# A change to a kernel

A Trainium2 kernel in Tile for eight cores. Each change is traced through the code before it is run; then its result is given, and at the end why.

## The inputs

From the reference program:

~~~python
kernel_name = 'mk_decoder_postln_d1_seqx_r8_e80d7c'
~~~

The reference program's inputs, by name, type and shape, before any split over the cores:

~~~text
x: bfloat16 [8, 256, 128]
ctx_1024: bfloat16 [8, 256, 128]
L0_attn_ln_scale: bfloat16 [128]
L0_attn_ln_bias: bfloat16 [128]
L0_attn_qkv_kernel: bfloat16 [128, 3, 1024]
L0_attn_out_kernel: bfloat16 [1024, 128]
L0_xattn_Wq: bfloat16 [128, 128]
L0_xattn_Wk: bfloat16 [128, 128]
L0_xattn_Wv: bfloat16 [128, 128]
L0_xattn_gru_wih: bfloat16 [384, 128]
L0_xattn_gru_whh: bfloat16 [384, 128]
L0_xattn_gru_bih: bfloat16 [384]
L0_xattn_gru_bhh: bfloat16 [384]
L0_xattn_slot_norm_w: bfloat16 [128]
L0_xattn_input_norm_w: bfloat16 [128]
L0_ffn_w_g: bfloat16 [128, 8]
L0_ffn_c_fc: bfloat16 [8, 128, 512]
L0_ffn_c_proj: bfloat16 [8, 512, 128]
~~~

## The kernel

This version passes the check below.

~~~python
from contextlib import ExitStack
import ml_dtypes
import numpy as np
from concourse import bass, mybir
from concourse.replica_groups import get_cc_xor_peer_info
BF = mybir.dt.bfloat16
F32 = mybir.dt.float32
FR = mybir.dt.float32r
U32 = mybir.dt.uint32
A = mybir.AluOpType
ACT = mybir.ActivationFunctionType
X = mybir.AxisListType.X
SH = ("core_a", "core_b", "hbm")
def input_shard_spec():
    return {"x": (None, SH, None), "ctx_1024": (SH, None, None)}
def _consts():
    q = np.arange(128)
    grp = (q % 32) // 8
    s = q % 8
    k = np.arange(32)
    ml = np.zeros((128, 128), np.float32)
    mr = np.zeros((128, 32), np.float32)
    for b in range(4):
        ml[b] = grp == b
        mr[b] = np.where(k // 8 == b, 0.0, -1e10)
    for a in range(8):
        ml[4 + a] = s == a
        mr[4 + a] = np.where(k % 8 <= a, 0.0, -1e10)
    mr = np.tile(np.repeat(mr, 8, axis=1), (1, 2))
    key = 2 * (q % 64) + q // 64
    strict = (key[:, None] < key[None, :]).astype(np.float32)
    brow = np.zeros((128, 128), np.float32)
    brow[:2] = 1.0
    e = np.zeros((128, 2), np.float32)
    e[0] = np.float32(ml_dtypes.bfloat16(1e-6))
    e[1] = np.float32(1e-6) - e[0]
    return np.concatenate([ml, mr, strict, brow, e], axis=1).astype(ml_dtypes.bfloat16)
def kernel(tc, ins, outs):
    nc = tc.nc
    out = outs[0]
    V, S, G, T = nc.vector, nc.scalar, nc.gpsimd, nc.tensor
    i = {k.replace("L0_", ""): v for k, v in ins.items()}
    ctab = nc.inline_tensor(_consts(), name="ctab")
    with tc.sbuf_pool(name="w", bufs=1) as wp, ExitStack() as es:
        pools = ExitStack()
        es.enter_context(pools)
        pp = pools.enter_context(tc.psum_pool(name="ps", bufs=4))
        pd = pools.enter_context(tc.psum_pool(name="pd", bufs=2))
        def sb(shape, dt, name):
            return wp.tile(shape, dt, name=name)
        def ps(name, dt=F32):
            return pp.tile([128, 512 if dt == F32 else 1024], dt, name=name, tag="ps")
        def ps2(name):
            return pd.tile([128, 2, 512], F32, name=name, tag="pd")
        sched = tc.manual_schedule(engines={mybir.EngineType.PE, mybir.EngineType.Activation, mybir.EngineType.DVE, mybir.EngineType.Pool})
        sched.__enter__()
        ARS, LNEXP, EXP, GELU = "abs_reciprocal_sqrt_and_small", "natural_log_exp_and_others", "exp_and_others", "gelu_and_others"
        S.preload_act_table_set(ARS)
        epst = sb([128, 3], F32, "epst")
        for n, v in enumerate((1e-6, 1e-5, 64e-5)):
            V.memset(epst[:, n:n + 1], v)
        xs = sb([128, 2, 128], BF, "xs")
        nc.sync.dma_start(out=xs[:], in_=i["x"].rearrange("s (p t) d -> (s p) t d", t=2))
        cb = sb([128, 898], BF, "cb")
        idn = sb([128, 128], BF, "idn")
        mL, mR = cb[:, 0:128], cb[:, 128:640]
        strict, brow, epsr = cb[:, 640:768], cb[:, 768:896], cb[:, 896:898]
        lnr = [sb([2, 128], BF, f"lnr{n}") for n in range(2)]
        lnv = sb([128, 4], F32, "lnv")
        def lnload(n, e=G):
            nm = ["attn_ln_scale", "attn_ln_bias", "xattn_slot_norm_w", "xattn_input_norm_w"][n]
            e.dma_start(out=lnr[n // 2][n % 2:n % 2 + 1, :], in_=i[nm].rearrange("(o p) -> o p", o=1))
        lnload(0)
        lnload(1, nc.sync)
        wqkv = sb([128, 3, 1024], BF, "wqkv")
        for n in range(3):
            if n == 2:
                nc.sync.dma_start(out=cb[:], in_=ctab[:, :])
            nc.sync.dma_start(out=wqkv[:, n], in_=i["attn_qkv_kernel"][:, n])
        ctx = sb([128, 2, 128], BF, "ctx")
        nc.sync.dma_start(out=ctx[:], in_=i["ctx_1024"].rearrange("o (p t) d -> (o p) t d", t=2))
        wo = sb([128, 8, 128], BF, "wo")
        nc.sync.dma_start(out=wo[:], in_=i["attn_out_kernel"].rearrange("(t p) d -> p t d", p=128))
        wi = sb([128, 6, 128], BF, "wi")
        nc.sync.dma_start(out=wi[:, 0:3], in_=i["xattn_gru_wih"].rearrange("(t p) d -> p t d", p=128))
        nc.sync.dma_start(out=wi[:, 3:6], in_=i["xattn_gru_whh"].rearrange("(t p) d -> p t d", p=128))
        fc = sb([128, 8, 512], BF, "fc")
        pj = sb([128, 8, 4, 128], BF, "pj")
        def ffn_load(h):
            S.dma_start(out=fc[:, 4 * h:4 * h + 4], in_=i["ffn_c_fc"][4 * h:4 * h + 4].rearrange("e d h -> d e h"))
            S.dma_start(out=pj[:, 4 * h:4 * h + 4].rearrange("p e t d -> p (e t) d"),
                        in_=i["ffn_c_proj"][4 * h:4 * h + 4].rearrange("e (t p) d -> p (e t) d", p=128))
        mhalf = sb([128, 2], F32, "mhalf")
        V.memset(mhalf[:], -0.5)
        V.memset(idn[:], 1.0)
        ones = sb([128, 512], BF, "ones")
        V.memset(ones[:], 1.0)
        brs = sb([1, 384], BF, "brs")
        bh = sb([128, 384], BF, "bh")
        V.memset(bh[:], 0.0)
        stepf = sb([8, 8], BF, "stepf")
        V.memset(stepf[:], 1.0)
        gA = sb([128, 8, 128], BF, "gA")
        gB = sb([64, 8, 256], BF, "gB")
        rhs2 = sb([8, 16], BF, "rhs2")
        V.memset(rhs2[:], 0.0)
        vw = sb([128, 2, 386], BF, "vw")
        V.memset(vw[:, :, 0:2], 1.0)
        pid = nc.vector.partition_id()
        G.affine_select(out=idn[:], in_=idn[:], pattern=[[1, 128]], compare_op=A.is_equal, fill=0.0, base=0, channel_multiplier=-1)
        iot = sb([128, 8], F32, "iot")
        G.iota(iot[:], pattern=[[1, 8]], base=0, channel_multiplier=0, allow_small_or_imprecise_dtypes=True)
        G.affine_select(out=stepf[:], in_=stepf[:], pattern=[[1, 8]], compare_op=A.is_gt, fill=0.0, base=0, channel_multiplier=-1)
        w3 = sb([128, 3, 128], BF, "w3")
        wg = sb([128, 8], BF, "wg")
        class LN:
            def __init__(self, src, name, eps, outt, lnexp=False):
                self.__dict__.update(src=src, name=name, eps=eps, outt=outt, lnexp=lnexp)
            def alloc(self):
                self.st = [sb([128, 6], F32, f"{self.name}st{t}") for t in range(2)]
                self.mv = sb([128, 2, 2], F32, f"{self.name}mv")
                self.ve = sb([128, 2], F32, f"{self.name}ve")
                self.r = sb([128, 2], F32, f"{self.name}r")
            def st1(self, t):
                V.bn_stats(out=self.st[t][:], in_=self.src[:, t])
            def ag(self, t):
                V.bn_aggr(out=self.mv[:, t], in_=self.st[t][:])
            def rstd(self):
                var = self.mv[:, :, 1]
                if self.lnexp:
                    S.activation(self.ve[:], var, ACT.Ln, bias=self.eps)
                    S.activation(self.r[:], self.ve[:], ACT.Exp, scale=-0.5)
                else:
                    S.activation(self.r[:], var, ACT.Abs_reciprocal_sqrt, bias=self.eps)
            def stats2(self):
                self.alloc()
                for f in (self.st1, self.ag):
                    for t in range(2):
                        f(t)
                self.rstd()
            def apply(self, t):
                V.tensor_scalar(self.outt[:, t], self.src[:, t], self.mv[:, t, 0:1], self.r[:, t:t + 1], op0=A.subtract, op1=A.mult)
        L = [ps2(f"L{hf}") for hf in range(2)]
        def heat(n, dst, c=512):
            for _ in range(n):
                T.matmul(dst[:, 0:c], lhsT=ones[:, 0:128], rhs=ones[:, 0:c], start=True, stop=True)
        heat(6, ps("warm"))
        xn = sb([128, 2, 128], BF, "xn")
        plv = ps("plv", BF)
        xT = sb([128, 2, 16, 8], BF, "xT")
        ln = LN(xs, "l0", epst[:, 0:1], xn)
        ln.stats2()
        S.preload_act_table_set(LNEXP)
        T.transpose(plv[:, 0:2], lnr[0][:], idn[0:2, 0:2])
        pv_ = []
        for t in range(2):
            ln.apply(t)
            p = ps(f"pxT{t}", BF)
            T.transpose(p[:, 0:128], xn[:, t], idn[:])
            pv_.append(p[:, 0:128].rearrange("p (s j) -> p j s", s=8))
        V.tensor_copy(lnv[:, 0:2], plv[:, 0:2])
        heat(2, L[0][:, 0])
        V.tensor_scalar(xT[:, 0], pv_[0], lnv[:, 0:1], lnv[:, 1:2], op0=A.mult, op1=A.add)
        S.activation(xT[:, 1], pv_[1], ACT.Identity, scale=lnv[:, 0:1], bias=lnv[:, 1:2])
        idr = sb([128, 128], FR, "idr")
        V.tensor_copy(idr[:], idn[:])
        epsf = sb([128, 2], F32, "epsf")
        V.tensor_copy(epsf[:], epsr)
        lnload(2)
        lnload(3)
        for n, nm in enumerate(["Wq", "Wk", "Wv"]):
            G.dma_start(out=w3[:, n], in_=i["xattn_" + nm][:, :])
        bih, bhh = i["xattn_gru_bih"], i["xattn_gru_bhh"]
        G.dma_start(out=brs[0:1, 0:384], in_=bih.rearrange("(o p) -> o p", o=1))
        G.dma_start(out=bh[0:1, :], in_=bhh.rearrange("(o p) -> o p", o=1))
        G.dma_start(out=wg[:], in_=i["ffn_w_g"][:, :])
        x1 = sb([128, 2, 128], BF, "x1")
        cnt_all = sb([8, 16], BF, "cnt_all")
        cnt = sb([1, 16], BF, "cnt")
        G.memset(gB[:], 0.0)
        before = sb([8, 1], BF, "before")
        cc = es.enter_context(tc.collective(replica_groups=[list(range(8))], shared_outs=[x1[:], cnt_all[:], gA[:], gB[:]], sems=4))
        r1, r2, r3, r4 = cc.sems
        xTf = xT[:].rearrange("p t j s -> p (t j s)")
        qT = sb([128, 8, 256], BF, "qT")
        kTa = sb([128, 8, 256], BF, "kTa")
        va = sb([128, 2, 1024], BF, "va")
        E = sb([128, 2, 2, 32, 8], BF, "E")
        En = sb([128, 2, 2, 32, 8], BF, "En")
        PT = sb([128, 2, 2, 8, 32], BF, "PT")
        nm = sb([128, 2, 2, 8], BF, "nm")
        sm = sb([128, 2, 2, 8], F32, "sm")
        rs = sb([128, 2, 2, 8], BF, "rs")
        def proj1(w, n, eng):
            p = ps("pqk")
            for m in range(2):
                T.matmul(p[:, m * 256:m * 256 + 256], lhsT=wqkv[:, w, (2 * n + m) * 128:(2 * n + m) * 128 + 128], rhs=xTf, start=True, stop=True)
            d = (qT, kTa)[w][:, 2 * n:2 * n + 2].rearrange("p a b -> p (a b)")
            if eng == "a":
                S.copy(d, p[:])
            else:
                V.tensor_copy(d, p[:])
        def linit(hf):
            for par in range(2):
                T.matmul(L[hf][:, par, 0:256], lhsT=mL, rhs=mR[:, 0:256], start=True, stop=False, skip_group_check=True)
        def proj_v(t, n):
            p = ps("pv")
            T.matmul(p[:], lhsT=xTf[:, t * 128:t * 128 + 128], rhs=wqkv[:, 2, n * 512:n * 512 + 512], start=True, stop=True)
            S.copy(va[:, t, n * 512:n * 512 + 512], p[:])
        def logits(hf):
            for h4 in range(4):
                for t in range(2):
                    for gq in range(4):
                        for par in range(2):
                            c = t * 128 + gq * 32
                            o = L[hf][32 * gq:32 * gq + 32, par, 0:256].rearrange("p (k u) -> p u k", u=8)
                            T.matmul(o[:, t * 4 + h4], lhsT=qT[64 * par:64 * par + 64, hf * 4 + h4, c:c + 32],
                                     rhs=kTa[64 * par:64 * par + 64, hf * 4 + h4, c:c + 32], start=False, stop=False,
                                     skip_group_check=True, tile_position=(64 * par, 32 * gq))
        def mx(hf):
            Lh = L[hf][:, :, 0:256]
            V.tensor_reduce(out=nm[:, hf], in_=Lh.rearrange("p a (k u) -> p a u k", u=8), axis=X, op=A.max, negate=True)
        def sub(hf):
            Lh = L[hf][:, :, 0:256]
            for par in range(2):
                T.matmul(Lh[:, par].rearrange("p (k u) -> p k u", u=8), lhsT=idn[:],
                         rhs=nm[:, hf, par].unsqueeze(1).to_broadcast([128, 32, 8]), start=False, stop=True, skip_group_check=True)
        def ex(hf):
            S.activation(E[:, hf].rearrange("p a k u -> p a (k u)"), L[hf][:, :, 0:256], ACT.Exp, scale=0.125)
        def nsum(hf):
            V.tensor_reduce(out=sm[:, hf], in_=E[:, hf].rearrange("p a k u -> p a u k"), axis=X, op=A.add)
        def norm(hf):
            with nc.allow_low_precision(reason="softmax weights are rounded to bf16"):
                V.reciprocal(rs[:, hf], sm[:, hf])
            for par in range(2):
                V.tensor_tensor(En[:, hf, par], E[:, hf, par], rs[:, hf, par].unsqueeze(1).to_broadcast([128, 32, 8]), op=A.mult)
            V.transpose(PT[:, hf].rearrange("p a u q -> p (a u) q"), En[:, hf].rearrange("p a k u -> p a u k"))
        cms = sb([128, 2], F32, "cms")
        cme = sb([128, 2], F32, "cme")
        cjunk = sb([128, 128], BF, "cjunk")
        ctn = sb([128, 2, 128], BF, "ctn")
        cr = sb([128, 2], F32, "cr")
        proj1(0, 0, "a")
        proj1(1, 0, "v")
        proj1(0, 1, "v")
        proj1(1, 1, "a")
        linit(0)
        proj1(0, 2, "a")
        for t in range(2):
            S.activation(cjunk[:], ctx[:, t], ACT.Square, scale=128 ** -0.5, accum_out=cms[:, t:t + 1])
        G.tensor_scalar(cme[:], cms[:], 1e-6, None, op0=A.add)
        G.tensor_tensor(cr[:], cme[:], mhalf[:], op=A.pow)
        for t in range(2):
            G.tensor_scalar(ctn[:, t], ctx[:, t], cr[:, t:t + 1], None, op0=A.mult)
        logits(0)
        mx(0)
        proj1(1, 2, "v")
        proj1(0, 3, "a")
        proj1(1, 3, "v")
        sub(0)
        ex(0)
        linit(1)
        proj_v(0, 0)
        ffn_load(0)
        logits(1)
        nsum(0)
        mx(1)
        proj_v(0, 1)
        proj_v(1, 0)
        sub(1)
        norm(0)
        ex(1)
        proj_v(1, 1)
        ffn_load(1)
        nsum(1)
        norm(1)
        pre = pd.tile([128, 2, 1024], BF, name="pre", tag="pd")
        for n in range(6):
            T.transpose(pre[:, 0, n * 128:n * 128 + 128], wi[:, n], idn[:])
        for t in range(2):
            T.transpose(pre[:, 1, t * 128:t * 128 + 128], ctn[:, t], idn[:])
        T.transpose(pre[:, 1, 256:258], lnr[1][:], idn[0:2, 0:2])
        wT = sb([128, 768], BF, "wT")
        S.copy(wT[:], pre[:, 0, 0:768])
        C = [ps(f"C{gq}") for gq in range(4)]
        cT = sb([128, 2, 2, 4, 8, 16], BF, "cT")
        def av(hf):
            for t in range(2):
                for h4 in range(4):
                    for par in range(2):
                        for gq in range(4):
                            o = ((hf * 2 + t) * 4 + h4) * 32
                            h = 2 * (hf * 4 + h4) + par
                            T.matmul(C[gq][64 * par:64 * par + 64, o:o + 32], lhsT=va[32 * gq:32 * gq + 32, t, h * 64:h * 64 + 64],
                                     rhs=PT[32 * gq:32 * gq + 32, hf, par, t * 4 + h4], start=True, stop=True,
                                     skip_group_check=True, tile_position=(32 * gq, 64 * par))
            for gq in range(4):
                d = cT[:, hf, :, :, :, 4 * gq:4 * gq + 4].rearrange("p t h s j -> p (t h) j s")
                sr = C[gq][:, hf * 256:hf * 256 + 256].rearrange("p (h j s) -> p h j s", h=8, j=4)
                if gq % 2 and hf == 1:
                    V.tensor_copy(d, sr)
                else:
                    S.copy(d, sr)
        av(0)
        pA = pd.tile([128, 2, 512], F32, name="pA", tag="pd")
        heat(1, pA[:, 1])
        T.matmul(pA[:, 0, 0:128], lhsT=w3[:, 1], rhs=w3[:, 0], start=True, stop=True)
        T.matmul(pA[:, 0, 128:512], lhsT=w3[:, 2], rhs=wT[:, 0:384], start=True, stop=True)
        heat(3, pA[:, 1])
        av(1)
        heat(1, pA[:, 1])
        AB = sb([128, 512], BF, "AB")
        S.copy(AB[:], pA[:, 0])
        V.tensor_copy(lnv[:, 2:4], pre[:, 1, 256:258])
        V.tensor_scalar(lnv[:, 2:3], lnv[:, 2:3], float(128 ** -0.5), None, op0=A.mult)
        pnT = sb([128, 256], BF, "pnT")
        S.activation(pnT[:], pre[:, 1, 0:256], ACT.Copy, scale=lnv[:, 3:4])
        y1 = sb([128, 2, 128], F32, "y1")
        x1s = sb([128, 2, 128], BF, "x1s")
        ln = LN(y1, "l1", epst[:, 1:2], x1s, lnexp=True)
        for t in range(2):
            p = ps("po")
            for hf in range(2):
                for h4 in range(4):
                    T.matmul(p[:, 0:128], lhsT=cT[:, hf, t, h4].rearrange("p s j -> p (s j)"), rhs=wo[:, hf * 4 + h4], start=hf + h4 == 0, stop=hf + h4 == 4)
            V.tensor_tensor(y1[:, t], p[:, 0:128], xs[:, t], op=A.add)
        ln.alloc()
        for f in (ln.st1, ln.ag):
            for t in range(2):
                f(t)
        pK = pd.tile([128, 2, 512], F32, name="pK", tag="pd")
        T.matmul(pK[:, 0, 0:256], lhsT=AB[:, 0:128], rhs=pnT[:], start=True, stop=True)
        kT = sb([128, 256], BF, "kT")
        S.activation(kT[:], pK[:, 0, 0:256], ACT.Copy, scale=lnv[:, 2:3])
        ln.rstd()
        S.preload_act_table_set(EXP)
        pvw = pd.tile([128, 2, 512], F32, name="pvw", tag="pd")
        for t in range(2):
            T.matmul(pvw[:, t, 0:384], lhsT=ones[0:1, 0:128], rhs=brs[0:1, 0:384], start=True, stop=False)
            T.matmul(pvw[:, t, 0:384], lhsT=pnT[:, t * 128:t * 128 + 128], rhs=AB[:, 128:512], start=False, stop=True)
        T.matmul(pK[:, 1, 0:384], lhsT=ones[0:1, 0:128], rhs=brs[0:1, 0:384], start=True, stop=True)
        heat(5, ps("hx"))
        ln.apply(0)
        ln.apply(1)
        n1 = cc.remote_dma_broadcast_einops(x1[:].rearrange("p t d -> p (t d)"), x1s[:].rearrange("p t d -> p (t d)"),
                                            remote_sem=r1, rearrange="R (S p) f -> S (R p) f")
        for t in range(2):
            S.copy(vw[:, t, 2:258], pvw[:, t, 0:256])
            S.activation(vw[:, t, 258:386], pvw[:, t, 256:384], ACT.Copy, scale=2.0)
        epsb = sb([128, 386], BF, "epsb")
        V.tensor_copy(epsb[:, 0:2], epsr)
        V.tensor_scalar(epsb[:, 2:258], pK[:, 1, 0:256], epsf[:, 0:1], None, op0=A.mult)
        V.tensor_scalar(epsb[:, 258:386], pK[:, 1, 256:384], epsf[:, 0:1], 2.0, op0=A.mult, op1=A.mult)
        V.tensor_copy(before[:], stepf[:, bass.ds(pid, 1)])
        pools.close()
        pp = pools.enter_context(tc.psum_pool(name="pt", bufs=7))
        wb = pools.enter_context(tc.psum_pool(name="pw", bufs=1))
        warm = wb.tile([128, 512], F32, name="warm2", tag="pw")
        cc.wait_inc(r1, n1, acquire=[x1[:]])
        h = [x1[:, t] for t in range(2)]
        junk = sb([128, 128], BF, "junk")
        y2 = sb([128, 2, 128], F32, "y2")
        x2 = sb([128, 2, 128], BF, "x2")
        ln = LN(y2, "l2", epst[:, 2:3], x2)
        ln.alloc()
        bhs = [bh] + [sb([128, 384], BF, f"bhs{k}") for k in range(2)]
        ms, r, ph = {}, {}, {}
        def rms(it, t):
            if t == 0:
                ms[it] = sb([128, 2], F32, f"ms{it}")
                r[it] = sb([128, 2], FR, f"r{it}")
            V.tensor_tensor_reduce(junk[:], h[t], h[t], 1.0 / 128, 1e-6 * 4 ** it, A.mult, A.add, ms[it][:, t:t + 1])
            G.tensor_tensor(r[it][:, t:t + 1], ms[it][:, t:t + 1], mhalf[:, 0:1], op=A.pow)
        def tr(it, t):
            if t == 0:
                ph[it] = [ps(f"phT{k}", BF) for k in range(2)]
            T.transpose(ph[it][t][:, 0:128], h[t], idn[:])
        for t in range(2):
            rms(0, t)
            tr(0, t)
        x18 = sb([128, 2, 128], F32, "x18")
        for k in range(2):
            G.tensor_tensor(bhs[k + 1][:], bhs[k][:], bhs[k][:], op=A.add)
        for it in range(3):
            n_ = f"i{it}"
            hT = sb([128, 256], BF, n_ + "hT")
            psc = [ps(f"psc{mt}") for mt in range(2)]
            for t in range(2):
                S.copy(hT[:, t * 128:t * 128 + 128], ph[it][t][:, 0:128])
                for mt in range(2):
                    T.matmul(psc[mt][:, t * 128:t * 128 + 128], lhsT=kT[:, mt * 128:mt * 128 + 128], rhs=hT[:, t * 128:t * 128 + 128], start=True, stop=True, skip_group_check=True)
                if t == 0:
                    heat(1, warm, 256)
            sc = sb([128, 512], F32, n_ + "sc")
            for mt in range(2):
                S.copy(sc[:, mt * 256:mt * 256 + 256], psc[mt][:, 0:256])
            prb = ps("prb")
            gh = sb([128, 2, 384], F32, n_ + "gh")
            pgh = [ps(f"pgh{t}") for t in range(2)]
            def ghm(t, a):
                if a == 0:
                    T.matmul(pgh[t][:, 0:384], lhsT=brow, rhs=bhs[it][:], start=True, stop=False, skip_group_check=True)
                else:
                    T.matmul(pgh[t][:, 0:384], lhsT=hT[:, t * 128:t * 128 + 128], rhs=wT[:, 384:768], start=False, stop=True, skip_group_check=True)
            ghm(0, 0)
            for t in range(2):
                T.matmul(prb[:, t * 128:t * 128 + 128], lhsT=r[it][:, t:t + 1].to_broadcast([128, 128]), rhs=idr[:], start=True, stop=True)
            ghm(0, 1)
            ghm(1, 0)
            ghm(1, 1)
            Em = sb([128, 2, 256], BF, n_ + "Em")
            zm = sb([128, 2], F32, n_ + "zm")
            rz = sb([128, 2], F32, n_ + "rz")
            Ep = sb([128, 2, 256], BF, n_ + "Ep")
            pg = [ps(f"pg{t}") for t in range(2)]
            for mt in range(2):
                mxt = sb([128, 2], F32, f"{n_}mx{mt}")
                ss = psc[mt][:, 0:256]
                V.tensor_tensor_reduce(ss, sc[:, mt * 256:mt * 256 + 256], prb[:, 0:256], 1.0, -3.0e38, A.mult, A.max, mxt[:, 0:1])
                V.tensor_scalar(mxt[:, 1:2], mxt[:, 0:1], -1.0, None, op0=A.mult)
                S.activation(Em[:, mt], ss, ACT.Exp, bias=mxt[:, 1:2], accum_out=zm[:, mt:mt + 1])
            for t in range(2):
                S.activation(gh[:, t], pgh[t][:, 0:384], ACT.Copy, scale=0.5 ** it)
            for mt in range(2):
                V.reciprocal(rz[:, mt:mt + 1], zm[:, mt:mt + 1])
                V.tensor_scalar(Ep[:, mt], Em[:, mt], rz[:, mt:mt + 1], None, op0=A.mult)
            for t in range(2):
                T.matmul(pg[t][:, 2:386], lhsT=brow, rhs=epsb[:, 2:386], start=True, stop=False, skip_group_check=True)
            heat(1, warm)
            for t in range(2):
                T.matmul(prb[:, 256 + t:257 + t], lhsT=brow, rhs=epsb[:, 0:1], start=t == 0, stop=False, skip_group_check=True)
            for mt in range(2):
                for t in range(2):
                    T.matmul(prb[:, 256 + t:257 + t], lhsT=Ep[:, mt, t * 128:t * 128 + 128], rhs=vw[:, mt, 0:1], start=False, stop=mt == 1, skip_group_check=True)
                for t in range(2):
                    T.matmul(pg[t][:, 2:386], lhsT=Ep[:, mt, t * 128:t * 128 + 128], rhs=vw[:, mt, 2:386], start=False, stop=mt == 1, skip_group_check=True)
            heat(8, warm)
            hn_ = [sb([128, 128], BF, f"{n_}h{t}") for t in range(2)]
            def two(c, dt, nm):
                return [sb([128, c], dt, f"{n_}{nm}{t}") for t in range(2)]
            tz, P, nn, om, nw, tzh = two(256, BF, "tz"), two(128, F32, "P"), two(128, BF, "nn"), two(128, BF, "om"), two(128, BF, "nw"), two(128, BF, "tzh")
            zh = two(128, BF if it < 2 else F32, "zh")
            de2 = sb([128, 2], F32, n_ + "de")
            de = [de2[:, t:t + 1] for t in range(2)]
            k2 = 2.0 ** it
            base = h
            if it == 2:
                S.activation(x18[:], x1[:], ACT.Copy, scale=8.0)
                for t in range(2):
                    G.tensor_tensor(x18[:, t], x18[:, t], h[t], op=A.add)
                base = [x18[:, t] for t in range(2)]
            V.reciprocal(de2[:], prb[:, 256:258])
            for t in range(2):
                V.scalar_tensor_tensor(pg[t][:, 2:258], pg[t][:, 2:258], de[t], gh[:, t, 0:256], op0=A.mult, op1=A.add)
                S.activation(tz[t][:], pg[t][:, 2:258], ACT.Tanh, scale=0.5)
                G.tensor_tensor(tzh[t][:], tz[t][:, 128:256], h[t], op=A.mult)
                G.tensor_tensor(zh[t][:], tzh[t][:], base[t], op=A.add)
            for t in range(2):
                V.scalar_tensor_tensor(P[t][:], tz[t][:, 0:128], 1.0, gh[:, t, 256:384], op0=A.add, op1=A.mult)
                V.tensor_scalar(om[t][:], tz[t][:, 128:256], -k2, k2, op0=A.mult, op1=A.add)
                V.scalar_tensor_tensor(pg[t][:, 258:386], pg[t][:, 258:386], de[t], P[t][:], op0=A.mult, op1=A.add)
                S.activation(nn[t][:], pg[t][:, 258:386], ACT.Tanh, scale=0.5)
            if it < 2:
                h = [hn_[t][:] for t in range(2)]
                V.tensor_tensor(nw[0][:], nn[0][:], om[0][:], op=A.mult)
                V.tensor_tensor(hn_[0][:], nw[0][:], zh[0][:], op=A.add)
                V.tensor_tensor(nw[1][:], nn[1][:], om[1][:], op=A.mult)
                tr(it + 1, 0)
                heat(1, warm, 256)
                rms(it + 1, 0)
                V.tensor_tensor(hn_[1][:], nw[1][:], zh[1][:], op=A.add)
                tr(it + 1, 1)
                rms(it + 1, 1)
            else:
                for t in range(2):
                    V.tensor_tensor(nw[t][:], nn[t][:], om[t][:], op=A.mult)
                    V.tensor_tensor(y2[:, t], nw[t][:], zh[t][:], op=A.add)
                    if t:
                        ln.ag(0)
                    else:
                        ln.st1(0)
                ln.st1(1)
                ln.ag(1)
                S.preload_act_table_set(ARS)
                ln.rstd()
                S.preload_act_table_set(GELU)
                for _ in range(5):
                    T.matmul(warm[:], lhsT=nw[1][:], rhs=ones[:], start=True, stop=True)
        for t in range(2):
            ln.apply(t)
        pools.close()
        pd_ = pools.enter_context(tc.psum_pool(name="pdn", bufs=4))
        pu_ = pools.enter_context(tc.psum_pool(name="pup", bufs=4))
        def psd(name, dt=F32):
            return pd_.tile([128, 512 if dt == F32 else 1024], dt, name=name, tag="pd")
        def psu(name):
            return pu_.tile([128, 512], F32, name=name, tag="pu")
        x2T = sb([128, 2, 2, 64], BF, "x2T")
        px = []
        for t in range(2):
            p = pu_.tile([128, 1024], BF, name=f"px2{t}", tag="pu")
            T.transpose(p[:, 0:128], x2[:, t], idn[:])
            V.tensor_copy(x2T[:, :, t], p[:, 0:128].rearrange("d (h p) -> d h p", h=2))
        xm = sb([128, 2, 128], BF, "xm")
        for H in range(2):
            for t in range(2):
                nc.sync.dma_start(out=xm[t * 64:t * 64 + 64, H], in_=x2[H * 64:H * 64 + 64, t])
        xh = [x2T[:, H].rearrange("d t p -> d (t p)") for H in range(2)]
        pgt = psd("pgt")
        for H in range(2):
            T.matmul(pgt[:, H * 8:H * 8 + 8], lhsT=xh[H], rhs=wg[:], start=True, stop=True)
        units = [(e, H) for H in range(2) for e in range(8)]
        hTs, pos = {}, {}
        def up(k):
            e, H = units[k]
            hT = hTs[k] = sb([128, 4, 128], BF, f"hT{k}")
            p = psu("pfc")
            for m in range(4):
                T.matmul(p[:, m * 128:m * 128 + 128], lhsT=fc[:, e, m * 128:m * 128 + 128], rhs=xh[H], start=True, stop=True)
            S.activation(hT[:].rearrange("p a b -> p (a b)"), p[:], ACT.Gelu)
        def down(k):
            e, H = units[k]
            if k % 2 == 0:
                pos[k] = psd("ppj")
            po = pos[k] = pos[k - k % 2]
            o = po[:, (k % 2) * 128:(k % 2) * 128 + 128]
            for q in range(4):
                T.matmul(o, lhsT=hTs[k][:, q], rhs=pj[:, e, q], start=q == 0, stop=q == 3, skip_group_check=True)
        lg = sb([128, 2, 8], F32, "lg")
        V.tensor_copy(lg[:].rearrange("p t e -> p (t e)"), pgt[:, 0:16])
        msk = sb([128, 2, 16], BF, "msk")
        pr = sb([128, 2, 2], F32, "pr")
        top = sb([128, 2, 8], F32, "top")
        ix = sb([128, 2, 8], U32, "ix")
        ixf = sb([128, 2, 2], F32, "ixf")
        df = sb([128, 2, 2], F32, "df")
        for t in range(2):
            V.max(out=top[:, t], in_=lg[:, t])
        for t in range(2):
            V.max_index(out=ix[:, t], in_max=top[:, t], in_values=lg[:, t])
        V.tensor_tensor(df[:, :, 0], top[:, :, 0], top[:, :, 1], op=A.subtract)
        V.tensor_copy(ixf[:], ix[:, :, 0:2])
        for t in range(2):
            for c in range(2):
                V.tensor_scalar(msk[:, t, c * 8:c * 8 + 8], iot[:], ixf[:, t, c:c + 1], None, op0=A.is_equal)
        up(0)
        up(1)
        S.activation(df[:, :, 1], df[:, :, 0], ACT.Tanh, scale=0.5)
        up(2)
        up(3)
        down(0)
        for t in range(2):
            T.matmul(pgt[0:1, 16:32], lhsT=ones[:, 0:1], rhs=msk[:, t], start=t == 0, stop=t == 1)
        up(4)
        down(1)
        V.tensor_copy(cnt[:], pgt[0:1, 16:32])
        n2 = cc.remote_dma_broadcast_einops(cnt_all[:], cnt[:], remote_sem=r2, repeat="R p f -> S (R p) f")
        V.tensor_scalar(pr[:, :, 0], df[:, :, 1], 0.5, 0.5, op0=A.mult, op1=A.add)
        V.tensor_scalar(pr[:, :, 1], df[:, :, 1], -0.5, 0.5, op0=A.mult, op1=A.add)
        up(5)
        down(2)
        up(6)
        cc.wait_inc(r2, n2, acquire=[cnt_all[:]])
        V.tensor_copy(rhs2[:, 8:16], cnt_all[:, 0:8])
        wts = sb([128, 2, 8], F32, "wts")
        for H in range(2):
            o = pgt[:, 32 + H * 16:48 + H * 16]
            if H == 1:
                T.matmul(o, lhsT=ones[:, 0:128], rhs=msk[:, 0], start=True, stop=False, skip_group_check=True)
            T.matmul(o, lhsT=strict, rhs=msk[:, H], start=H == 0, stop=False, skip_group_check=True)
            T.matmul(o, lhsT=before[:, 0:1].to_broadcast([8, 128]), rhs=cnt_all[:], start=False, stop=False, skip_group_check=True)
            T.matmul(o, lhsT=ones[0:8, 0:128], rhs=rhs2[:], start=False, stop=True, skip_group_check=True)
        down(3)
        up(7)
        down(4)
        up(8)
        down(5)
        keep = sb([128, 2, 16], BF, "keep")
        kw = sb([128, 2, 8], F32, "kw")
        for t in range(2):
            V.scalar_tensor_tensor(keep[:, t], pgt[:, 32 + t * 16:48 + t * 16], 640.0, msk[:, t], op0=A.is_lt, op1=A.mult)
        for t in range(2):
            V.tensor_scalar(kw[:, t], keep[:, t, 0:8], pr[:, t, 0:1], None, op0=A.mult)
        for t in range(2):
            V.scalar_tensor_tensor(wts[:, t], keep[:, t, 8:16], pr[:, t, 1:2], kw[:, t], op0=A.mult, op1=A.add)
        y = sb([128, 2, 128], BF, "y")
        na = [sb([128, 2, 128], F32, f"acc{e}") for e in range(8)]
        def add(k):
            e, H = units[k]
            o = pos[k][:, (k % 2) * 128:(k % 2) * 128 + 128]
            w = wts[:, H, e:e + 1]
            if k == 1:
                V.tensor_scalar(na[1][:, 0], o, w, None, op0=A.mult)
                return
            prev = na[e - (2 if H == 0 else 1)][:, H] if e else xm[:, H]
            V.scalar_tensor_tensor(na[e][:, H], o, w, prev, op0=A.mult, op1=A.add)
        yl = sb([128, 2, 128], F32, "yl")
        ln = LN(yl, "l3", epst[:, 1:2], y)
        ln.alloc()
        def rstd0():
            V.tensor_scalar_add(ln.ve[:, 0:1], ln.mv[:, 0, 1:2], 1e-5)
            G.tensor_tensor(ln.r[:, 0:1], ln.ve[:, 0:1], mhalf[:, 0:1], op=A.pow)
        def last():
            e, H = units[15]
            V.scalar_tensor_tensor(yl[:, 1], pos[15][:, 128:256], wts[:, 1, 7:8], na[6][:, 1], op0=A.mult, op1=A.add)
        for k in range(6, 16):
            if k + 3 < 16:
                up(k + 3)
            if k == 15:
                S.preload_act_table_set(ARS)
            down(k)
            if k == 7:
                for j in range(8):
                    add(j)
                V.tensor_tensor(yl[:, 0], na[6][:, 0], na[7][:, 0], op=A.add)
            elif k == 9:
                add(8)
                ln.st1(0)
                add(9)
                ln.ag(0)
            elif k == 11:
                add(10)
                rstd0()
                add(11)
            elif k == 13:
                ln.apply(0)
                n4 = cc.remote_dma_broadcast_einops(gA[:], y[:, 0], remote_sem=r4, repeat="R p f -> S p R f")
                add(12)
                add(13)
        add(14)
        last()
        ln.st1(1)
        ln.ag(1)
        S.activation(ln.r[:, 1:2], ln.mv[:, 1, 1:2], ACT.Abs_reciprocal_sqrt, bias=ln.eps)
        ln.apply(1)
        cc.wait_inc(r4, n4, acquire=[gA[:]])
        for t in range(2):
            nc.sync.dma_start(out=out[:, 0:128].rearrange("b (p t) d -> t p b d", t=2)[t], in_=gA[t * 64:t * 64 + 64])
        sched.__exit__(None, None, None)
        for arm in tc.SwitchCoreId([mybir.EngineType.Pool], n=128):
            me_ = arm.logical % 8
            if me_ == 0:
                tot = 2 * sum(bin(get_cc_xor_peer_info(arm.logical + k, k).peer_dma_mask).count("1") for k in range(1, 8))
                cc.wait_inc(r3, tot, acquire=[gB[:]])
            else:
                pi = get_cc_xor_peer_info(arm.logical, me_)
                for t in range(2):
                    cc.remote_dma(gB[:, me_, t * 128:t * 128 + 128], y[t * 64:t * 64 + 64, 1], remote_sem=r3, pid=pi.peer_pid,
                                  routing_id=pi.peer_routing_id, dma_engine_mask=pi.peer_dma_mask)
        es.close()
        outB = out[:, 128:256].rearrange("b (p t) d -> p b t d", t=2)
        for t in range(2):
            S.dma_start(out=outB[:, 0, t], in_=y[t * 64:t * 64 + 64, 1])
        nc.sync.dma_start(out=outB[:, 1:8].rearrange("p b t d -> p b (t d)"), in_=gB[:, 1:8])
~~~

## The check

Each version is built for the chip and then run in the instruction-level simulator with its race detector on. The run must end, and the outputs must be finite and agree with the reference within bounds. A version can fail by a data race, a semaphore race, a deadlock, NaN or inf, wrong values, a read of memory that it has not written, or a refusal by the build. The simulator fills memory that was never written with NaN and refuses most reads of bytes that still belong to an earlier tile. Tile gives a tile its slot at its first write; tiles of one tag take their slots in the order in which the code first writes them, while other ready work may be reordered; a deadlock over slots is found when the kernel is built.

## Change 1, to the kernel above

~~~diff
--- before.py
+++ after.py
@@ -520,10 +520,11 @@
             S.activation(hT[:].rearrange("p a b -> p (a b)"), p[:], ACT.Gelu)
         def down(k):
             e, H = units[k]
-            if k % 2 == 0:
+            c = k % 2 if k < 8 else 0
+            if c == 0:
                 pos[k] = psd("ppj")
-            po = pos[k] = pos[k - k % 2]
-            o = po[:, (k % 2) * 128:(k % 2) * 128 + 128]
+            pos[k] = po = pos[k - c]
+            o = po[:, c * 128:c * 128 + 128]
             for q in range(4):
                 T.matmul(o, lhsT=hTs[k][:, q], rhs=pj[:, e, q], start=q == 0, stop=q == 3, skip_group_check=True)
         lg = sb([128, 2, 8], F32, "lg")
@@ -587,7 +588,8 @@
         na = [sb([128, 2, 128], F32, f"acc{e}") for e in range(8)]
         def add(k):
             e, H = units[k]
-            o = pos[k][:, (k % 2) * 128:(k % 2) * 128 + 128]
+            c = k % 2 if k < 8 else 0
+            o = pos[k][:, c * 128:c * 128 + 128]
             w = wts[:, H, e:e + 1]
             if k == 1:
                 V.tensor_scalar(na[1][:, 0], o, w, None, op0=A.mult)
@@ -602,7 +604,7 @@
             G.tensor_tensor(ln.r[:, 0:1], ln.ve[:, 0:1], mhalf[:, 0:1], op=A.pow)
         def last():
             e, H = units[15]
-            V.scalar_tensor_tensor(yl[:, 1], pos[15][:, 128:256], wts[:, 1, 7:8], na[6][:, 1], op0=A.mult, op1=A.add)
+            V.scalar_tensor_tensor(yl[:, 1], pos[15][:, 0:128], wts[:, 1, 7:8], na[6][:, 1], op0=A.mult, op1=A.add)
         for k in range(6, 16):
             if k + 3 < 16:
                 up(k + 3)
@@ -613,21 +615,19 @@
                 for j in range(8):
                     add(j)
                 V.tensor_tensor(yl[:, 0], na[6][:, 0], na[7][:, 0], op=A.add)
+                ln.st1(0)
+                ln.ag(0)
+                rstd0()
+            elif k == 8:
+                add(8)
             elif k == 9:
-                add(8)
-                ln.st1(0)
                 add(9)
-                ln.ag(0)
-            elif k == 11:
+            elif k == 10:
                 add(10)
-                rstd0()
-                add(11)
-            elif k == 13:
                 ln.apply(0)
                 n4 = cc.remote_dma_broadcast_einops(gA[:], y[:, 0], remote_sem=r4, repeat="R p f -> S p R f")
-                add(12)
-                add(13)
-        add(14)
+            elif 10 < k < 15:
+                add(k)
         last()
         ln.st1(1)
         ln.ag(1)
~~~

### Trace

1. The diff, in order.
 - `down(k)`: the column index becomes `c = k % 2 if k < 8 else 0`. A new `psd("ppj")` tile is taken whenever `c == 0`. This touches tag "pd" of pool "pdn" (4 bufs).
 - `add(k)`: the PSUM read offset uses the same `c`.
 - `last()`: reads `pos[15][:, 0:128]` instead of `128:256`.
 - Loop, k = 7: gains `ln.st1(0)`, `ln.ag(0)` and `rstd0()`. These touch `yl[:, 0]`, `st[0]`, `mv[:, 0]`, `ve[:, 0:1]` and `r[:, 0:1]`.
 - Loop, k = 8 to 14: one `add` per trip. `ln.apply(0)` and the `r4` broadcast move from k = 13 to k = 10. The trailing `add(14)` moves inside the loop.

2. Indexing in `down`. At k = 0, c = 0, so `pos[0]` is new and columns 0:128 are written. At k = 1, c = 1, so `pos[1] = po = pos[0]` and columns 128:256 are written. At k = 7, c = 1 and the tile is `pos[6]`. At k = 8, c = 0 and the tile is new. At k = 9, c is 0 because k is not below 8, so the tile is new again. At k = 15 the tile is new and columns 0:128 are written. In the chained assignment `pos[k] = po = pos[k - c]` the right side is evaluated first, so the c = 0 case only reassigns the tile just made. The tiles are p0, p2, p4, p6 and p8 through p15: twelve instead of eight.

3. Do the readers use the same columns as the writers? `add` repeats the expression for `c`. For k = 1, 3, 5, 7 it reads 128:256, where `down` wrote; for k = 8 to 14 it reads 0:128. `last()` reads 0:128 of `pos[15]`, exactly where `down(15)` wrote. No unwritten half of a bank is read, and the `add` and `last` reads match what was written.

4. Can twelve tiles plus `pgt` rotate through four slots without a cycle? PE, Activation, DVE and Pool are under `manual_schedule`, so each runs in code order. First writes: `pgt` takes slot 0, p0 slot 1, p2 slot 2, p4 slot 3.
 - p6 (`down(6)`) needs `pgt` released. Its last readers are the two `keep` instructions on DVE, which stand before the loop and depend on PE work issued before `down(3)`.
 - p8 (`down(8)`) needs p0 released; its readers `add(0)` and `add(1)` stand in trip 7.
 - p9 needs p2, released by `add(2)` and `add(3)` in trip 7. p10 needs p4, and p11 needs p6, released by `add(6)` and `add(7)` in trip 7.
 - p12 needs p8, read by `add(8)` in trip 8. p13 needs p9 (`add(9)`, trip 9). p14 needs p10 (`add(10)`, trip 10). p15 needs p11 (`add(11)`, trip 11).

 Each releasing read precedes the claiming matmul in code order. Does any of those DVE reads sit behind a DVE instruction needing later PE work? `add(8)` through `add(11)` need only `down(8)` through `down(11)`. In trip 10 `apply(0)` waits for Pool's pow, issued in trip 7, whose input `ve` comes from DVE in trip 7. Every edge points backwards, so no slot cycle forms. Had the tiles been per unit while the adds stayed in batches at odd k, the distance would be shorter, but it would still be four.

5. PSUM banks. The Trainium skill's PSUM page says two engines on one bank and quadrant at once collide. Does `add(8)`, now issued at once after `down(8)`, overlap `down(9)` in its bank? p9 is a separate tile of 512 fp32 per partition, one whole bank, and two live tiles have different slots. The single-bank pairs k < 8 keep their old pattern: both halves are written before the adds of trip 7. `add(14)` now runs beside `down(15)`, but p14 and p15 are different slots. The separate tiles are what make the earlier adds conflict-free.

6. Accumulation flags. `first_mm` clears the written-bits of the whole bank over the quadrants it touches. In the shared pairs, group k (even) ends with `stop=q == 3` before group k+1 starts, so clearing its bits loses nothing. With a single group per bank from k = 8 there is nothing else to clear. The four matmuls of each group overwrite once and add three times.

7. The chain of adds. Units 8 to 15 are e = 0 to 7 with H = 1.
 - `add(8)`: prev is `xm[:, 1]`, writes `na[0][:, 1]`.
 - `add(9)`: prev is `na[0][:, 1]`, writes `na[1][:, 1]`.
 - `add(10)` in the k = 10 branch writes `na[2][:, 1]`.
 - The branch `10 < k < 15` gives `add(11)`, 12, 13 and 14, which writes `na[6][:, 1]`.
 - `last()` reads `na[6][:, 1]` and `wts[:, 1, 7:8]`.

 Was a unit dropped or added twice? The `elif` order sends 8, 9, 10 and 11 to 14 to one add each, 0 to 7 to trip 7, and 15 to `last`. All sixteen are counted once.

8. The half-0 layer norm. `yl[:, 0]` is written by `tensor_tensor(yl[:, 0], na[6][:, 0], na[7][:, 0])` directly before `st1(0)`. `add(6)` and `add(7)` stand before it. `ln.alloc()` ran before the loop, so `st`, `mv`, `ve` and `r` exist under those names, and `ln` is the "l3" object there. `ag(0)` reads `st[0]`; `rstd0` reads `mv[:, 0, 1:2]`, which `ag(0)` wrote. The back-to-back DVE chain is a read-after-write on one engine, which the Vector page calls unsafe without a semaphore; Tile tracks these RAW pairs and generates the waits. Pool's pow has only SBUF operands.

9. `apply(0)` at k = 10 reads `r[:, 0:1]`, written by `G.tensor_tensor(ln.r[:, 0:1], ...)` in trip 7. The DVE–Pool dependency goes through the tracked tile `r`. `y[:, 0]` is complete before the broadcast, which names it as source. Later `apply(1)` writes `y[:, 1]`, disjoint bytes.

10. The `r4` broadcast, earlier by three trips. Could an early remote write land in a `gA` still in use? `gA` has no local writer or reader before `cc.wait_inc(r4, n4, acquire=[gA[:]])`. It is listed in `shared_outs`, and by then every core has waited on `r2` for a contribution from all eight. `r4` has one broadcast and one wait, so no other increment can meet that wait. `n4` is still bound once before its use. The Pool order stays pow, then broadcast, then the `r3` block.

11. Space and legality. Pools "pdn" and "pup" still hold 4 + 4 banks, and no SBUF tile is added. Operand shapes are [128, 128], as before, and each `scalar_tensor_tensor` has one PSUM tensor input.

12. Weighing. The riskiest new access is the slot of p12 to p15, reused four units later. It closes because `add(8)` to `add(11)` are issued in their own trips, before `down(12)` to `down(15)`. The moved broadcast closes on `r4` having a single use and on the acquire of `gA`. No fault was found, so the forecast is that the check is passed.

Verdict before the run: it passes the check (chance of passing: 95 in 100).

### Result

The version passed the check.

## Why change 1 passed

A near version read memory that it had not written, or went out of bounds:

~~~text
concourse.bass_interp.WorkerFailure: Worker process crashed during simulation: 1 (exit code 1), 3 (exit code 1), 4 (exit code 1), 5 (exit code 1), 6 (exit code 1), 7 (exit code 1), 8 (exit code 1)
Worker 1 raised RuntimeError: Attempt to read data for sbuf tensor acc4_1198 (id: 188) accessed memory that's uninitialized
(The other workers' errors are in this exception's `raised`, and on stderr.)
~~~

From that version to this one:

~~~diff
--- before.py
+++ after.py
@@ -627,5 +627,5 @@
                 ln.apply(0)
                 n4 = cc.remote_dma_broadcast_einops(gA[:], y[:, 0], remote_sem=r4, repeat="R p f -> S p R f")
-            elif k < 15:
+            elif 10 < k < 15:
                 add(k)
         last()
~~~

The loop is `for k in range(6, 16)`, and trip 6 has no branch of its own, so it falls to the last `elif`. The place where the change could most easily have broken is that catch-all. `elif 10 < k < 15:` admits only 11, 12, 13 and 14, so trip 6 adds nothing and units 0 to 7 are added in order in trip 7.

In the near version `elif k < 15:` also admits k = 6. `add(6)` is unit e = 6, H = 0, so `prev = na[e - (2 if H == 0 else 1)][:, H]` is `na[4][:, 0]`, the tile named `acc4`. Its half 0 is first written by `add(4)` in trip 7. The message names that tile: "sbuf tensor acc4_1198 ... uninitialized".

The deciding rules are the index arithmetic in the code and the checker's refusal of unwritten bytes, shown by the message.

The other change also holds. From k = 8 each unit has a whole tile of tag "pd", and the tile it replaces, four tiles back, was read by an add in an earlier trip: `add(8)` in trip 8 stands before `down(12)` in trip 12.

On a chip. No chip run of this version is shown, and a pass in the simulator leaves that open.

The trace in hindsight. The forecast was right. Step 7 decided it by counting each unit once, "0 to 7 to trip 7", but it never ran trip 6, the one trip that the lower bound 10 keeps out; the riskiest place in step 12 is therefore not the one that broke the near version. Step 10 is false in "every core has waited on `r2`": only this core's readers of `cnt_all` wait, through the acquire, and peers may not have received their counts. Its other ground, that `gA` has no earlier local reader or writer, holds. The last sentence of step 4's closing paragraph contradicts itself: the four is the distance in tiles, which batching leaves alone, while the trips from read to claim would fall, to three for `add(8)`. The last sentence of step 5 credits the separate tiles with too much: Tile orders two engines' accesses to one bank of a tile, so in a shared tile one of `add(8)` and `down(9)` would wait for the other and not collide with it. The pass settles for the build the slot rotation of step 4, and for the simulator the moved broadcast of steps 9 and 10.

To carry over. When batched work in an if/elif chain is spread over single trips with a range test, run every trip of the loop through the chain, those with no branch of their own included, and check that each running-sum operand is written before the add that reads it.
